# Cross-attention, feed-forward, second attention and routed experts with split fp16 operands

A Trainium2 kernel in raw Bass, and a series of changes to it. Each change is traced through the code, then its result is given.

The kernel keeps 2048 tokens in `X` in SBUF and runs 32 attention steps (eight head groups by four token chunks), then a feed-forward block, then a second attention with eight routed experts, tile by tile. Weights and activations are split into fp16 high and low halves, and `group3` sums three matmul passes per product in PSUM. The tensor engine does projections, scores, transposes and output products in eight banks; the scalar engine writes high halves and exponentials; the vector engine writes low halves, softmax terms and the additions to `X`; Pool splits the weights. SP loads raw pieces, stores split ones in `w_split` and loads them back later. Every hand-over between engines is a counted semaphore, such as `p_lo`, `s_plo`, `y_mm`, `y_add` and `w_lo`.

## The inputs

The reference program's inputs, by name, type and shape:

~~~text
x: float32 [32, 64, 512]
ctx_4096: float32 [32, 64, 512]
L0_xattn_Wq: float32 [512, 4096]
L0_xattn_bq: float32 [4096]
L0_xattn_Wkv: float32 [512, 2048]
L0_xattn_bkv: float32 [2048]
L0_xattn_Wo: float32 [4096, 512]
L0_xattn_bo: float32 [512]
L0_ffn_gate_w: float32 [512, 8]
L0_ffn_up_w: float32 [512, 1024]
L0_ffn_down_w: float32 [1024, 512]
L0_ffn_fc1_w: float32 [512, 256]
L0_ffn_fc2_w: float32 [256, 512]
L0_ffn_expert_w: float32 [256, 256]
L0_ffn_ln_gamma: float32 [512]
L0_ffn_ln_beta: float32 [512]
L1_xattn_wq: float32 [512, 512]
L1_xattn_wk: float32 [128, 512]
L1_xattn_wv: float32 [128, 512]
L1_xattn_wo: float32 [512, 512]
L1_xattn_ln_w: float32 [512]
L1_ffn_W_gate: float32 [512, 8]
L1_ffn_b_gate: float32 [8]
L1_ffn_W_e: float32 [8, 512, 512]
L1_ffn_b_e: float32 [8, 512]
~~~

## The kernel

This version passes the check below. Parts that the changes do not touch are left out, as marked.

~~~python
from contextlib import ExitStack
import concourse.bass as bass
from concourse import mybir
F32 = mybir.dt.float32
F16 = mybir.dt.float16
U32 = mybir.dt.uint32
ACT = mybir.ActivationFunctionType
ALU = mybir.AluOpType
AX = mybir.AxisListType
ds = bass.ds
P = 128
D = 512
KC = D // P
NTOK = 32 * 64
NT = NTOK // P
NC = 4
CH = NTOK // NC
TC = CH // P
BC = CH // 64
NG = 8
HG = 4
HD1 = 16
INT = 1024
LAT = 256
NE = 8
EPS = 1e-5
WS = 64.0
UN = 1.0 / WS
UN2 = UN * UN
PS = 64.0
# ... lines 31 to 33 left out
JOBS = ((UP, 0), (UP, 1), (FC1, 0), (FC1, 1), (UP, 2), (EX, 0), (UP, 3), (EX, 1)) + tuple((UP, m) for m in range(4, 8))
PASSES = ((0, 0), (0, 1), (1, 0))
FIRST = (4, 5, 0, 1, 2, 3)
# ... lines 37 to 40 left out
PIECES = (WQ, UP0, UP1, SMALL, DN0, DN1, FC2KV, WO, 8, 9, 12, 13, 10, 11, 14, 15)
def build(nc, x, ctxT, wB, wX, biasB, bo, gam, bet, lnw, be, bg, w_split, out):
    with ExitStack() as stack:
        def sb(name, cols, dt=F16):
            return stack.enter_context(nc.sbuf_tensor(name, [P, cols], dt))[:, :]
        def sem(name):
            return stack.enter_context(nc.semaphore(name))
        banks = [stack.enter_context(nc.psum_tensor(f"bank{i}", [P, 512], F32))[:, :] for i in range(8)]
        banks16 = [b.bitcast(F16) for b in banks]
        X = sb("X", NT * D, F32).rearrange("p (t d) -> p t d", t=NT)
        CT = sb("CT", NC * 2 * KC * CH).rearrange("p (c s k n) -> p c s k n", c=NC, s=2, k=KC)
# ... lines 52 to 54 left out
        AW = sb("AW", 10240)
# ... lines 56 to 75 left out
        def parts(region, off, k, n):
            return region[:, off:off + 2 * k * n].rearrange("p (s k n) -> p s k n", s=2, k=k)
# ... lines 78 to 80 left out
        XT = R1.rearrange("p (c s k n) -> p c s k n", c=NC, s=2, k=KC)
        GW = 10240
# ... lines 83 to 90 left out
        V = R4[:, 7168:9216].rearrange("p (b s d) -> p b s d", b=BC, s=2)
# ... lines 92 to 157 left out
        def alone(eng, sem_, value):
            eng.wait_ge(sem_, value)
            eng.sem_inc(waits_passed, 1)
        block = stack.enter_context(nc.Block())
        def conv_of_group(g, j):
            return 7 + j if g == 1 else 11 + 5 * (g - 2) + j
        EX0, EXL = 10, 41
        spare_conv = [EX0] + [11 + 10 * i + k for i in range(3) for k in (3, 4, 8, 9)] + [EXL + m for m in range(3)]
        NX = len(spare_conv)
        LAST_CONV = EXL + 3
        @block.sync
        def _(sp):
# ... lines 170 to 199 left out
            def store(x, conv):
                sp.wait_ge(w_lo, conv + 1)
                dst = w_split[ds(x, 1)].rearrange("a p n -> (a p) n") if not isinstance(x, int) else w_split[x]
                sp.dma_start(dst, staged).then_inc(st_out, 16)
# ... lines 204 to 222 left out
            sp.dma_start(R3, be.broadcast_to([P, NE * D])).then_inc(be_in, 16)
            sp.wait_ge(bo_added, NT)
            sp.dma_start(gamb, gam.broadcast_to([P, D])).then_inc(gb_in, 16)
            sp.dma_start(betb, bet.broadcast_to([P, D])).then_inc(gb_in, 16)
# ... lines 227 to 231 left out
            def expert(e):
                ready(8 + e, 0, 2048, R1 if e < 4 else R2, 4096 * (e % 4), 2048, we_in[e])
# ... lines 234 to 262 left out
        def _(pool):
# ... lines 264 to 270 left out
            def split(conv, src, hi, lo, scale=WS, row_scale=None):
                if row_scale is None:
                    g.tensor_scalar(src, src, scale, 1.0, ALU.mult, ALU.mult).then_inc(w_scaled, 1)
                else:
                    for k in range(KC):
                        last = g.tensor_scalar(src[:, k * D:(k + 1) * D], src[:, k * D:(k + 1) * D],
                                               row_scale[:, k:k + 1], scale, ALU.mult, ALU.mult)
                    last.then_inc(w_scaled, 1)
                alone(pool, w_scaled, conv + 1)
                g.tensor_scalar(hi, src, 1.0, 1.0, ALU.mult, ALU.mult).then_inc(w_hi, 1)
                pool.wait_ge(w_hi, conv + 1)
                g.tensor_tensor(lo, src, hi, ALU.subtract).then_inc(w_lo, 1)
            def halves(region, off, total, start=0, n=None):
                n = total if n is None else n
                return region[:, off + start:off + start + n], region[:, off + total + start:off + total + start + n]
            FINE = 512
            def split_fine(conv, src, hi, lo, scale):
                n = src.shape[1]
                cuts = [slice(a, a + FINE) for a in range(0, n, FINE)]
                if scale is None:
                    pool.sem_inc(w_scaled, 1)
# ... lines 292 to 300 left out
                for q in cuts:
                    last = g.tensor_tensor(lo[:, q], src[:, q], hi[:, q], ALU.subtract)
                last.then_inc(w_lo, 1)
            def landed(k):
                pool.wait_ge(raw_in[k % 2], 16 * (k // 2 - 1))
# ... lines 306 to 309 left out
            def group_piece(k, slot, arrivals, par, j):
                alone(pool, raw_in[slot], arrivals * 16)
                off, n = ((0, 2048), (4096, 1024), (6144, 2048))[j]
                hi, lo = halves(R2, GW * par + off, n)
                split(k, raw[:, slot, 0:n], hi, lo)
            def add_bo(c):
                for t in range(c * TC, (c + 1) * TC):
                    pool.wait_ge(n_xn, t + 1)
                    g.tensor_tensor(X[:, t, :], X[:, t, :], bob, ALU.add).then_inc(bo_added, 1)
            pool.wait_ge(id_ready, 2)
            g.memset(V[64:P, :, 1, :], 0.0).then_inc(z_ready, 1)
# ... lines 321 to 337 left out
            def spare_piece(conv, slot, arrivals, stored, row_scale=None):
# ... lines 339 to 343 left out
                    for k in range(KC):
                        last = g.tensor_scalar(src[:, k * D:(k + 1) * D], src[:, k * D:(k + 1) * D],
                                               row_scale[:, k:k + 1], WS, ALU.mult, ALU.mult)
                    last.then_inc(w_scaled, 1)
                if stored is not None:
                    alone(pool, st_out, stored * 16)
                alone(pool, w_scaled, conv + 1)
                g.tensor_scalar(hi, src, 1.0, 1.0, ALU.mult, ALU.mult).then_inc(w_hi, 1)
                pool.wait_ge(w_hi, conv + 1)
                g.tensor_tensor(lo, src, hi, ALU.subtract).then_inc(w_lo, 1)
            for j in range(3):
                group_piece(7 + j, (7 + j) % 2, (7 + j) // 2 - 1, 1, j)
            add_bo(2)
            add_bo(3)
            pool.wait_ge(n_lo, NT)
            spare_piece(EX0, EX0 % 2, EX0 // 2 - 1, None, row_scale=lnwT)
            with pool.Fori(0, 3) as i:
                for par in range(2):
                    pool.wait_ge(y_mm, i * 32 + 16 * (par + 1))
# ... lines 363 to 381 left out
            def add_experts(n):
                for e in range(1, NE):
                    pool.wait_ge(e_rel, n * NE + e + 1)
                    if e > 1:
                        pool.wait_ge(e_acc, n * (NE - 1) + e - 1)
                    g.tensor_tensor(acc, acc, tmp[:, e % 2, :], ALU.add).then_inc(e_acc, 1)
                pool.wait_ge(e_acc, n * (NE - 1) + NE - 1)
                xt = X[:, ds(n, 1), :].rearrange("p a d -> p (a d)")
                g.tensor_tensor(xt, xt, acc, ALU.add).then_inc(x_done, 1)
            add_experts(0)
            with pool.Fori(1, NT) as n:
                add_experts(n)
        def newton(dve, s, k, n, sem_r0, sem_a, sem_a2, sem_b, sem_r):
# ... lines 395 to 399 left out
            dve.wait_ge(sem_a2, n + 1)
            nc.vector.tensor_scalar(a_, b_, -0.5, 1.5, ALU.mult, ALU.add).then_inc(sem_b, 1)
            dve.wait_ge(sem_b, n + 1)
            nc.vector.tensor_tensor(r_, r0, a_, ALU.mult).then_inc(sem_r, 1)
# ... lines 404 to 416 left out
        def chunk_var(dve, c):
# ... lines 418 to 420 left out
            dve.wait_ge(n_mv, c * TC + TC)
            nc.vector.tensor_scalar(croot[:, 0:TC], cmv[:, :, 1], EPS, None, ALU.add).then_inc(n_arg, 1)
        def chunk_root(act, c):
            root(act, croot, TC, c, n_arg, n_ln, n_r0)
        def chunk_newton(dve, c):
            newton(dve, croot, TC, c, n_r0, n_a, n_a2, n_b, n_r)
        def chunk_xn(dve, n, t, xt, buf):
            if t >= 2:
                dve.wait_ge(n_lo, n - 1)
            nc.vector.tensor_scalar(buf[:, t % 2, :], xt, cmv[:, t, 0:1], croot[:, 5 * TC + t:5 * TC + t + 1],
                                    ALU.subtract, ALU.mult).then_inc(n_xn, 1)
        def tile_lo(dve, n, par, src, turned=None):
            dve.wait_ge(n_hi, n + 1)
            w(dve, n_turned, n - 1 if turned is None else turned)
            nc.vector.tensor_tensor(xs[:, par, 1, :], src, xs[:, par, 0, :], ALU.subtract).then_inc(n_lo, 1)
        def tile_hi(act, n, par, src, turned=None):
            act.wait_ge(n_xn, n + 1)
# ... lines 438 to 446 left out
        def tile_store(act, n, bank, dst):
            act.wait_ge(n_turned, n + 1)
            nc.scalar.activation(dst, banks16[bank][:, 0:2 * KC * P].rearrange("p (a n) -> p a n", a=2 * KC),
                                 ACT.Copy).then_inc(n_stored, 1)
        def norm_stats(dve, n, par, xt, rms=False):
            s = stat[:, 16 * par:16 * par + 16]
            nc.vector.bn_stats(s[:, 0:6], xt).then_inc(n_bn, 1)
            alone(dve, n_bn, n + 1)
            nc.vector.bn_aggr(s[:, 6:8], s[:, 0:6]).then_inc(n_mv, 1)
            dve.wait_ge(n_mv, n + 1)
            nc.vector.tensor_scalar(s[:, 8:9], s[:, 7:8], 1.0 + EPS if rms else 1.0, EPS * EPS if rms else EPS,
                                    ALU.mult, ALU.add).then_inc(n_arg, 1)
        def norm_root(act, n, par):
            root(act, stat[:, 16 * par + 8:16 * par + 14], 1, n - 24, n_arg, n_ln, n_r0)
        def norm_apply(dve, n, par, xt, buf):
            s = stat[:, 16 * par:16 * par + 16]
            newton(dve, s[:, 8:14], 1, n - 24, n_r0, n_a, n_a2, n_b, n_r)
            nc.vector.tensor_scalar(buf, xt, s[:, 6:7], s[:, 13:14], ALU.subtract, ALU.mult).then_inc(n_xn, 1)
        def attn_stat(n):
            return n * 2 + 30 if not isinstance(n, int) or n > 1 else 32 + n
        def ffn_stat(n):
            return n * 2 + 35 if not isinstance(n, int) or n < NT - 2 else 48 + n
        def attn_turn(n):
            return n * 2 + 31 if not isinstance(n, int) or n > 0 else 32
# ... lines 471 to 476 left out
        def x_tile(n):
            return X[:, n, :] if isinstance(n, int) else X[:, ds(n, 1), :].rearrange("p a d -> p (a d)")
        @block.tensor
        def _(pe):
            pe.wait_ge(id_ready, 1)
            def group3(dst, pairs, incs, last_needs=None):
                m = len(pairs) * len(PASSES)
                k = 0
                for a, b in pairs:
                    if k == m - len(PASSES) and last_needs is not None:
                        pe.wait_ge(*last_needs)
                    for sa, sb_ in PASSES:
                        last = pe.matmul(dst, a(sa), b(sb_), start=(k == 0), stop=(k == m - 1))
                        k += 1
                if incs is not None:
                    last.then_inc(incs, 1)
                return last
            def b_proj(s, c, par, j, place=None):
                n = s * 6 + (j if place is None else place)
                w(pe, p_lo, n - 1)
                if isinstance(s, int) and 0 < s < NC and j == 4:
                    pe.wait_ge(w_lo, s + 4)
                if j < 5:
                    W_ = WBq[par] if j < 4 else WBkv[par]
                    src = XT if j < 4 else CT
                    cols = slice(j * P, (j + 1) * P) if j < 4 else slice(0, P)
                    group3(banks[j % 2], [(lambda p, k=k: W_[:, p, k, cols], lambda p, k=k: src[:, c, p, k, :])
                                          for k in range(KC)], p_mm)
                else:
                    for t in range(TC):
                        last = group3(banks[1][:, t * P:(t + 1) * P],
                                      [(lambda p, k=k: CT[:, c, p, k, t * P:(t + 1) * P],
                                        lambda p, k=k: WBkv[par][:, p, k, P:2 * P]) for k in range(KC)], None)
                    last.then_inc(p_mm, 1)
            def b_scores(s, hf):
                for blk in range(8):
                    b, hp = 4 * hf + blk // 2, blk % 2
                    last = group3(banks[2 + hf][:, blk * 64:(blk + 1) * 64],
                                  [(lambda p: qT[:, p, b, 2 * hp:2 * hp + 2, :].rearrange("p h l -> p (h l)"),
                                    lambda p: kT[:, p, b * 64:(b + 1) * 64])], None)
                last.then_inc(s_mm, 1)
            def b_turn(s, hf):
                pe.wait_ge(s_plo, s * 2 + hf + 1)
                for blk in range(8):
                    last = pe.transpose(banks16[4 + hf][:, blk * P:(blk + 1) * P],
                                        PPb[:, 8 * hf + blk].rearrange("p s m -> p (s m)"), ident)
                last.then_inc(t_mm, 1)
            def b_pv(s, jb):
                pe.wait_ge(t_ev, s * 2 + jb // 2 + 1)
                if jb == 0:
                    pe.wait_ge(p_lo, s * 6 + 6)
                if jb >= 2:
                    pe.wait_ge(o_lo, s * 4 + jb - 1)
                elif not (isinstance(s, int) and s == 0):
                    pe.wait_ge(y_add, s * 4 + jb - 1)
                out_v = banks[6 + jb % 2].rearrange("p (h b l) -> p h b l", h=HG, b=2)
                for bb in range(2):
                    b = 2 * jb + bb
                    for p in range(2):
                        last = pe.matmul(out_v[:, :, bb, :], V[:, b, p, :],
                                         PTb[:, b * 256:(b + 1) * 256], start=(p == 0), stop=(p == 1))
                last.then_inc(o_mm, 1)
            def b_out(s, par, t):
                pe.wait_ge(o_lo, s * 4 + (3 if t == 0 else 4))
                if t >= 2:
                    pe.wait_ge(y_add, s * 4 + t - 1)
                group3(banks[6 + t % 2], [(lambda p, h=h: oT[:, p, h, t * P:(t + 1) * P],
                                           lambda p, h=h: WBo[par][:, p, h, :]) for h in range(HG)], y_mm)
            def bank_read(c, q):
                kind, m = JOBS[q]
                if kind == UP:
                    pe.wait_ge(u_rel, c * 8 + m + 1)
                else:
                    pe.wait_ge(u_lo, c * 12 + q + 1)
            def ffn_job(c, q):
                kind, m = JOBS[q]
# ... lines 553 to 564 left out
                group3(banks[q % 2], [(lambda p, k=k: wt[:, p, k, m * P:(m + 1) * P], lambda p, k=k: src[:, p, k, :])
                                      for k in range(n)], u_mm)
            def b_step(s, c, par, last, norm=None, split=None):
                def turn(t):
                    if norm is not None:
                        tile_turn(pe, norm + t, t % 2, 2 + t % 2, norm + t - 1)
                pe.wait_ge(p_lo, 6 if isinstance(s, int) and s == 0 else s * 6 + 5)
                b_scores(s, 0)
                b_scores(s, 1)
                def out(t):
                    if not (isinstance(s, int) and s == 0):
                        b_out(s - 1, par if c > 0 else 1 - par, t)
                if last:
                    for t in range(TC):
                        out(t)
                    b_turn(s, 0)
                    b_turn(s, 1)
                    b_pv(s, 0)
                    b_pv(s, 1)
                    turn(0)
                    turn(1)
                    b_pv(s, 2)
                    b_pv(s, 3)
                    b_out(s, par, 0)
                    b_out(s, par, 1)
                    turn(2)
                    turn(3)
                    b_out(s, par, 2)
                    b_out(s, par, 3)
                    pe.wait_ge(n_stored, norm + TC)
                    return
                def proj(j):
                    b_proj(s + 1, (c + 1) % NC, par if c < NC - 1 else 1 - par, j)
                if split is not None:
                    pe.wait_ge(w_lo, split)
                out(0)
                out(1)
                proj(0)
                out(2)
                out(3)
                proj(1)
                proj(2)
                b_turn(s, 0)
                b_turn(s, 1)
                proj(3)
                b_pv(s, 0)
                b_pv(s, 1)
                turn(0)
                turn(1)
                proj(4)
                b_pv(s, 2)
                b_pv(s, 3)
                proj(5)
                turn(2)
                turn(3)
                if norm is not None:
                    pe.wait_ge(n_stored, norm + TC)
            pe.wait_ge(w0_lo, 1)
            pe.wait_ge(ctx_lo, 1)
            pe.wait_ge(z_ready, 1)
            for place, j in enumerate(FIRST):
                if place == 2:
                    for t in range(TC):
                        tile_turn(pe, t, t % 2, 2 + t % 2, t - 1)
# ... lines 629 to 632 left out
                b_proj(0, 0, 0, j, place)
                if place >= 4:
                    for t in (0, 1) if place == 4 else (2, 3):
                        tile_turn(pe, TC + t, t % 2, 2 + t % 2, TC + t - 1)
            pe.wait_ge(n_stored, 2 * TC)
            for s in range(NC):
                b_step(s, s, 0, False, (s + 2) * TC if s < 2 else None, conv_of_group(1, 2) + 1 if s == NC - 1 else None)
            with pe.Fori(0, 3) as i:
                for k in range(8):
                    split = i * 10 + (conv_of_group(2 + k // NC, 2) + 1) if k % NC == NC - 1 else None
                    b_step(i * 8 + (NC + k), k % NC, 1 - k // NC, False, None, split)
            for s in range(28, 32):
                b_step(s, s % NC, 1, s == 31, NT if s == 31 else None)
            def ffn_chunk(c, last):
                for q in range(12):
                    ffn_job(c, q)
                for t in range(TC):
                    if t >= 2:
                        pe.wait_ge(f_y, c * TC + t - 1)
                    bd, bf = (6, 7) if t % 2 == 0 else (2, 3)
                    tt = slice(t * P, (t + 1) * P)
                    if t == 0 and isinstance(c, int):
                        pe.wait_ge(dn_in, 32)
                        pe.wait_ge(fc2_in, 16)
                    if t == 0:
                        pe.wait_ge(u_lo, c * 12 + 11)
                    group3(banks[bd], [(lambda p, k=k: hT[:, p, k, tt], lambda p, k=k: Wdn[:, p, k, :])
                                       for k in range(INT // P)], f_mm, (u_lo, c * 12 + 12) if t == 0 else None)
                    group3(banks[bf], [(lambda p, k=k: eoT[:, p, k, tt], lambda p, k=k: Wfc2[:, p, k, :])
                                       for k in range(2)], f_mm)
                    n = c * TC + NT + TC
                    if last and t == 0:
                        tile_turn(pe, 32, 0, 4, 32)
# ... lines 666 to 675 left out
            def project(n, ctx_t, tt):
                pe.wait_ge(n_stored, attn_turn(n) + 1)
                group3(banks[0], [(lambda p, k=k: tt[:, p, k, :], lambda p, k=k: Wq1[:, p, k, :]) for k in range(KC)], a_q)
                group3(banks[1][:, 0:256], [(lambda p, k=k: ctx_t(p, k), lambda p, k=k: Wkv1[:, p, k, :])
                                            for k in range(KC)], a_kv)
            def turn_q(n):
                pe.wait_ge(a_qlo, n + 1)
                for t in range(16):
                    bank, k = 4 + t // 8, t % 8
                    last = pe.transpose(banks16[bank][:, k * P:(k + 1) * P],
                                        qs[:, 2 * t:2 * t + 2].rearrange("p h s d -> p (h s d)"), ident)
                last.then_inc(a_tq, 1)
            def turn_k(n):
                pe.wait_ge(a_kdup, n + 1)
                for g in range(NG):
                    last = pe.transpose(banks16[6][:, g * P:(g + 1) * P], ks[:, g].rearrange("p j s d -> p (j s d)"), ident)
                last.then_inc(a_tk, 1)
# ... lines 693 to 742 left out
            def expert(n, e, tt):
                if isinstance(n, int) and n == 0:
                    pe.wait_ge(we_in[e], 16)
                if not (isinstance(n, int) and n == 0 and e < 2):
                    pe.wait_ge(e_bias, n * NE + e - 1 if e > 0 else n * NE)
                group3(banks[2 + e % 2], [(lambda p, k=k: tt[:, p, k, :], lambda p, k=k: We[e][:, p, k, :])
                                          for k in range(KC)], e_mm)
            def attn_step(n, buf, ctx_t):
                one, two, more = has(n, 1), has(n, 2), has(n, -1)
                scores(n, 0)
                if two:
                    expert(n - 2, 6, T2[buf])
                scores(n, 1)
                if two:
                    expert(n - 2, 7, T2[buf])
                if one:
                    tile_turn(pe, ffn_stat(n - 1), 0, 7, ffn_turn(n - 1))
                turn_p(n, 0)
                if one:
                    gate(n - 1, T2[1 - buf])
                    expert(n - 1, 0, T2[1 - buf])
                if more and not n_is_first(n):
                    pe.wait_ge(r_lg, n)
                    tile_turn(pe, attn_stat(n + 1), 1, 7, attn_turn(n + 1))
                weigh_v(n, 0)
                if one:
                    expert(n - 1, 1, T2[1 - buf])
                turn_p(n, 1)
                if n_is_first(n):
                    weigh_v(n, 1)
                    tile_turn(pe, attn_stat(1), 1, 7, attn_turn(1))
                if more:
                    project(n + 1, ctx_t, T2[buf])
                else:
                    expert(n - 1, 2, T2[1 - buf])
                if not n_is_first(n):
                    weigh_v(n, 1)
                if one:
                    expert(n - 1, 2 if more else 3, T2[1 - buf])
                if not more:
                    pe.wait_ge(r_lg, n)
                turn_o(n)
                if more:
                    turn_q(n + 1)
                if one:
                    expert(n - 1, 3 if more else 4, T2[1 - buf])
                if more:
                    pe.wait_ge(b_on, n * 2 + 2)
                    turn_k(n + 1)
                output(n)
                if one and more:
                    expert(n - 1, 4, T2[1 - buf])
                if one:
                    expert(n - 1, 5, T2[1 - buf])
            def ctx_tile(n):
                return lambda p, k: CT[:, n // TC, p, k, (n % TC) * P:(n % TC + 1) * P]
            for arrived in (wq_in, wkv_in, wo_in, g1_in):
                pe.wait_ge(arrived, 16)
            project(0, ctx_tile(0), T2[1])
            pe.wait_ge(z_ready, 4)
            turn_q(0)
            turn_k(0)
            for n in range(2):
                attn_step(n, n % 2, ctx_tile(n + 1))
            for e in (6, 7):
                pe.wait_ge(we_in[e], 16)
            with pe.Fori(0, 3) as i:
                for k in range(2, 6):
                    ch, t = (k + 1) // TC, (k + 1) % TC
                    attn_step(i * 4 + k, k % 2, lambda p, kc, ch=ch, t=t: CT[:, ds(i + ch, 1), p, kc, t * P:(t + 1) * P]
                              .rearrange("p a n -> p (a n)"))
            for n in range(NT - 2, NT):
                attn_step(n, n % 2, ctx_tile(n + 1) if n < NT - 1 else None)
            n = NT - 1
            for e in (6, 7):
# ... lines 818 to 823 left out
        def _(act):
# ... lines 825 to 837 left out
            def proj_hi(s, g, j, place=None):
# ... lines 839 to 843 left out
                else:
# ... lines 845 to 849 left out
                    last.then_inc(p_hi, 1)
            def o_part(s, g, jb):
                alone(act, o_mm, s * 4 + jb + 1)
                sc.activation(oT[:, 0, :, jb * P:(jb + 1) * P], banks[6 + jb % 2].rearrange("p (h n) -> p h n", h=HG), ACT.Identity,
                              bias=bias_col(g, 40)).then_inc(o_hi, 1)
            def b_step(s, g, gn, last, norm=None):
                def proj(j):
                    if not last:
                        proj_hi(s + 1, gn, j)
                def hi(t):
                    if norm is not None:
                        tile_hi(act, norm + t, t % 2, xnB[:, t % 2, :])
                def turned_x(t):
                    if norm is not None and norm < NT:
                        x_turned(norm + t, t)
                    elif norm is not None:
                        tile_store(act, norm + t, 2 + t % 2, T1[:, :, :, t * P:(t + 1) * P].rearrange("p s k n -> p (s k) n"))
                def exp(hf):
                    act.wait_ge(s_sub, s * 2 + hf + 1)
                    e = Eb[:, 8 * hf:8 * hf + 8, :]
                    sc.activation(e, e, ACT.Exp, scale=SC0).then_inc(s_exp, 1)
                def phi(hf):
                    act.wait_ge(s_prob, s * 2 + hf + 1)
                    sc.activation(PPb[:, 8 * hf:8 * hf + 8, 0, :], Eb[:, 8 * hf:8 * hf + 8, :], ACT.Copy).then_inc(s_phi, 1)
                def turned(hf):
                    act.wait_ge(t_mm, s * 2 + hf + 1)
                    sc.activation(PTb[:, hf * 1024:(hf + 1) * 1024], banks16[4 + hf], ACT.Copy).then_inc(t_ev, 1)
# ... lines 877 to 890 left out
                    o_part(s, g, 2)
                    o_part(s, g, 3)
                    hi(2)
                    hi(3)
                    turned_x(2)
                    turned_x(3)
                    return
                exp(0)
                exp(1)
                phi(0)
                phi(1)
                proj(0)
                proj(1)
                proj(2)
                turned(0)
                turned(1)
                if norm is not None:
                    chunk_root(act, norm // TC)
                proj(3)
                o_part(s, g, 0)
                o_part(s, g, 1)
                hi(0)
                hi(1)
                proj(4)
                turned_x(0)
                turned_x(1)
                hi(2)
                hi(3)
                o_part(s, g, 2)
                o_part(s, g, 3)
                proj(5)
                turned_x(2)
                turned_x(3)
            def q0_half(h):
                cols = slice(256 * h, 256 * h + 256)
                w0_part(WBq[0][:, 0, :, cols], raw_q0.rearrange("p (k n) -> p k n", k=KC)[:, :, cols])
            tile_hi(act, 0, 0, xnB[:, 0, :])
            tile_hi(act, 1, 1, xnB[:, 1, :])
            act.wait_ge(q0_in, 16)
            q0_half(0)
            act.wait_ge(bias_ready, 1)
# ... lines 932 to 958 left out
            for s in range(28, 32):
                b_step(s, s // NC, (s + 1) // NC, s == 31, NT if s == 31 else None)
            act.wait_ge(y_mm, NG * NC * TC)
            def y_root(n):
                root(act, ystat[:, 8:14], 1, n, y_arg, y_ln, y_r0)
# ... lines 964 to 1008 left out
            def expert(n, e):
                act.wait_ge(e_bias, n * NE + e + 1)
                if e == 0:
                    act.wait_ge(r_mask, n + 1)
                    w(act, x_done, n)
                dst = acc if e == 0 else tmp[:, e % 2, :]
                sc.activation(dst, tmp[:, e % 2, :], ACT.Relu, scale=msk[:, 16 + e:17 + e]).then_inc(e_rel, 1)
# ... lines 1016 to 1122 left out
        def _(dve):
# ... lines 1124 to 1126 left out
            def lo_of(n, t):
                tile_lo(dve, n, t % 2, xnB[:, t % 2, :])
            def w0_rest(n, dst, src, hi):
                dve.wait_ge(w0_hi, n)
                v.scalar_tensor_tensor(out=dst, in0=src, scalar=WS, in1=hi, op0=ALU.mult, op1=ALU.subtract).then_inc(w0_lo, 1)
            w0_rest(1, WBkv[0][:, 1].rearrange("p k n -> p (k n)"), raw_kv0, WBkv[0][:, 0].rearrange("p k n -> p (k n)"))
            dve.wait_ge(ctx_hi, 1)
            v.tensor_tensor(CT[:, 0, 1].rearrange("p k n -> p (k n)"), raw[:, 1, :],
                            CT[:, 0, 0].rearrange("p k n -> p (k n)"), ALU.subtract).then_inc(ctx_lo, 1)
            def q0_rest(h):
                cols = slice(256 * h, 256 * h + 256)
                w0_rest(2 + h, WBq[0][:, 1, :, cols], raw_q0.rearrange("p (k n) -> p k n", k=KC)[:, :, cols],
                        WBq[0][:, 0, :, cols])
# ... lines 1140 to 1151 left out
            def bias_col(g, a):
                return biases[:, ds(g + a, 1)] if not isinstance(g, int) else biases[:, g + a:g + a + 1]
            def lo(dst, src, bias, hi, done):
                v.scalar_tensor_tensor(out=dst, in0=src, scalar=bias, in1=hi, op0=ALU.add, op1=ALU.subtract).then_inc(done, 1)
            def proj_lo(s, g, j, place=None):
                dve.wait_ge(p_hi, s * 6 + (j if place is None else place) + 1)
                if j < 4:
                    lo(qT[:, 1, :, j, :], banks[j % 2].rearrange("p (b l) -> p b l", l=64), bias_col(g * HG, j), qT[:, 0, :, j, :], p_lo)
                elif j == 4:
                    lo(kT[:, 1, :], banks[0], bias_col(g, 32), kT[:, 0, :], p_lo)
                else:
                    vv = banks[1].rearrange("p (t d) -> p t d", t=TC)
                    for odd in range(2):
                        h = slice(64 * odd, 64 * odd + 64)
                        last = v.scalar_tensor_tensor(out=V[0:64, odd:BC:2, 1, :], in0=vv[h], scalar=UN,
                                                      in1=V[h, odd:BC:2, 0, :], op0=ALU.mult, op1=ALU.subtract)
                    last.then_inc(p_lo, 1)
            def b_step(s, c, g, gn, last, norm=None):
                first = None if norm is None else norm % NT
                def stats():
                    if isinstance(s, int) and s == NG * NC - 2:
                        chunk_stats(dve, NC, x_tile)
                    elif norm is not None:
                        if norm < NT:
                            dve.wait_ge(x_in[norm // TC], 16)
                        chunk_stats(dve, norm // TC, lambda t: x_tile(first + t))
                def xnorm(t):
                    if norm is not None:
                        xn_of(norm + t, t, x_tile(first + t))
                def xlo(t):
                    if norm is not None:
                        lo_of(norm + t, t)
                def proj(j):
                    if not last:
                        proj_lo(s + 1, gn, j)
# ... lines 1187 to 1190 left out
                def shift(hf):
                    n = s * 2 + hf + 1
                    S = banks[2 + hf].rearrange("p (k m) -> p k m", m=64)
                    dve.wait_ge(s_mm, n)
                    v.tensor_reduce(smx[:, blocks(hf)], S, AX.X, ALU.max).then_inc(s_max, 1)
                    dve.wait_ge(s_max, n)
                    v.tensor_tensor(Eb[:, blocks(hf), :], S, wide(smx[:, blocks(hf)]), ALU.subtract).then_inc(s_sub, 1)
                def prob(hf):
                    n = s * 2 + hf + 1
                    sums, recs = smx[:, 16 + 8 * hf:24 + 8 * hf], smx[:, 32 + 8 * hf:40 + 8 * hf]
                    dve.wait_ge(s_exp, n)
                    v.tensor_reduce(sums, Eb[:, blocks(hf), :], AX.X, ALU.add).then_inc(s_sum, 1)
                    dve.wait_ge(s_sum, n)
                    v.reciprocal(recs, sums).then_inc(s_rec, 1)
                    dve.wait_ge(s_rec, n)
                    v.scalar_tensor_tensor(out=Eb[:, blocks(hf), :], in0=Eb[:, blocks(hf), :], scalar=PS,
                                           in1=wide(recs), op0=ALU.mult, op1=ALU.mult).then_inc(s_prob, 1)
                def plo(hf):
                    dve.wait_ge(s_phi, s * 2 + hf + 1)
                    v.tensor_tensor(PPb[:, blocks(hf), 1, :], Eb[:, blocks(hf), :], PPb[:, blocks(hf), 0, :],
                                    ALU.subtract).then_inc(s_plo, 1)
                def olo(jb):
                    dve.wait_ge(o_hi, s * 4 + jb + 1)
                    cols = slice(jb * P, (jb + 1) * P)
                    lo(oT[:, 1, :, cols], banks[6 + jb % 2].rearrange("p (h n) -> p h n", h=HG), bias_col(g, 40),
                       oT[:, 0, :, cols], o_lo)
                def add(s, c, t):
                    dve.wait_ge(y_mm, s * 4 + t + 1)
                    if t == 0 and isinstance(s, int) and s < NC:
                        dve.wait_ge(bo_added, (s + 1) * TC)
                    elif t == 0 and c == NC - 1:
                        dve.wait_ge(bo_added, NT)
                    xt = x_tile(c * TC + t)
                    v.scalar_tensor_tensor(out=xt, in0=banks[6 + t % 2], scalar=UN2, in1=xt,
                                           op0=ALU.mult, op1=ALU.add).then_inc(y_add, 1)
                if last:
                    shift(0)
                    add(s - 1, c - 1, 0)
                    shift(1)
                    prob(0)
                    add(s - 1, c - 1, 1)
                    prob(1)
                    plo(0)
# ... lines 1234 to 1245 left out
                    xnorm(3)
                    olo(2)
                    olo(3)
                    add(s, c, 0)
                    xlo(2)
                    xlo(3)
                    for t in range(1, TC):
                        add(s, c, t)
                    return
                def add_last(t):
                    if not (isinstance(s, int) and s == 0):
                        add(s - 1, (c - 1) % NC, t)
                shift(0)
                shift(1)
                prob(0)
                add_last(0)
                prob(1)
                add_last(1)
                plo(0)
                plo(1)
                proj(0)
                add_last(2)
                add_last(3)
                stats()
                proj(1)
                proj(2)
                proj(3)
                if norm is not None:
                    chunk_newton(dve, norm // TC)
                xnorm(0)
                xnorm(1)
                olo(0)
                olo(1)
                xlo(0)
                xlo(1)
                proj(4)
                xnorm(2)
                xnorm(3)
                olo(2)
                olo(3)
                xlo(2)
                xlo(3)
                proj(5)
            dve.wait_ge(bias_ready, 1)
            proj_lo(0, 0, 4, 0)
            q0_rest(1)
            proj_lo(0, 0, 5, 1)
            dve.wait_ge(x_in[1], 16)
            chunk_stats(dve, 1, lambda t: x_tile(TC + t))
            proj_lo(0, 0, 0, 2)
            chunk_newton(dve, 1)
            xn_of(4, 0, x_tile(4))
            xn_of(5, 1, x_tile(5))
# ... lines 1299 to 1312 left out
            for s in range(28, 32):
                b_step(s, s % NC, s // NC, (s + 1) // NC, s == 31, NT if s == 31 else None)
            dve.wait_ge(y_add, 128)
            dve.wait_ge(gb_in, 32)
            def y_stats(n):
# ... lines 1318 to 1321 left out
                dve.wait_ge(y_mv, n + 1)
                v.tensor_scalar(ystat[:, 8:9], ystat[:, 7:8], EPS, None, ALU.add).then_inc(y_arg, 1)
            def y_norm(n):
                newton(dve, ystat[:, 8:14], 1, n, y_r0, y_a, y_a2, y_b, y_r)
                v.tensor_scalar(yn, yn, ystat[:, 6:7], ystat[:, 13:14], ALU.subtract, ALU.mult).then_inc(f_t, 1)
                dve.wait_ge(f_t, n + 1)
                v.tensor_tensor(yn, yn, gamb, ALU.mult).then_inc(f_g, 1)
            def y_add_to_x(n):
                dve.wait_ge(f_g, n + 1)
                v.tensor_tensor(yn, yn, betb, ALU.add).then_inc(f_b, 1)
                dve.wait_ge(f_b, n + 1)
                v.tensor_tensor(x_tile(n), x_tile(n), yn, ALU.add).then_inc(f_add, 1)
            def ffn_chunk(c, last):
                first = isinstance(c, int) and c == 0
                for q, (kind, m) in enumerate(JOBS):
# ... lines 1337 to 1357 left out
                    if kind == UP:
# ... lines 1359 to 1361 left out
                        dve.wait_ge(u_hi, c * 12 + q + 1)
                        v.tensor_tensor(hT[:, 1, m, :], h32, hT[:, 0, m, :], ALU.subtract).then_inc(u_lo, 1)
                    else:
                        dst = xlT if kind == FC1 else eoT
                        dve.wait_ge(u_hi, c * 12 + q + 1)
                        v.scalar_tensor_tensor(out=dst[:, 1, m, :], in0=banks[q % 2], scalar=UN,
                                               in1=dst[:, 0, m, :], op0=ALU.mult, op1=ALU.subtract).then_inc(u_lo, 1)
                m = c * TC + NT + TC
                def xnorm(t):
                    chunk_xn(dve, m + t, t, x_tile(c * TC + TC + t), rel)
                def xlo(t):
                    tile_lo(dve, m + t, t % 2, rel[:, t % 2, :])
                if last:
# ... lines 1375 to 1384 left out
                for t in range(TC):
# ... lines 1386 to 1389 left out
                    dve.wait_ge(f_rt, n + 1)
                    v.scalar_tensor_tensor(out=yn, in0=banks[bd], scalar=UN, in1=h32, op0=ALU.mult, op1=ALU.add).then_inc(f_y, 1)
                    if t == TC - 1:
                        break
# ... lines 1394 to 1404 left out
            def mask_of(n):
                dve.wait_ge(r_mm, n + 1)
                v.scalar_tensor_tensor(out=lgt, in0=banks[7][:, 0:NE], scalar=UN, in1=bgb,
                                       op0=ALU.mult, op1=ALU.add).then_inc(r_lg, 1)
                alone(dve, r_lg, n + 1)
                v.max(m8[:, 0:8], lgt).then_inc(r_top, 1)
# ... lines 1411 to 1419 left out
                w(dve, e_rel, n * NE)
                v.tensor_tensor(msk[:, 16:24], msk[:, 0:8], msk[:, 8:16], ALU.add).then_inc(r_mask, 1)
            def expert(n, e):
                dve.wait_ge(e_mm, n * NE + e + 1)
                if e == 2:
                    dve.wait_ge(e_rel, n * NE + 1)
                elif e > 2:
                    dve.wait_ge(e_acc, n * (NE - 1) + e - 2)
                else:
                    w(dve, e_acc, n * (NE - 1))
                v.scalar_tensor_tensor(out=tmp[:, e % 2, :], in0=banks[2 + e % 2], scalar=UN, in1=beb[:, e, :],
                                       op0=ALU.mult, op1=ALU.add).then_inc(e_bias, 1)
            def q_lo(n):
                dve.wait_ge(a_qhi, n + 1)
# ... lines 1434 to 1551 left out
def kernel(**inputs):
# ... lines 1553 to 1556 left out
    def rows(m, k):
        return m.reshape(k, P, m.shape[1]).transpose(1, 0, 2).reshape(P, -1)
# ... lines 1559 to 1585 left out
    args = [nc.dram_tensor(k, v.shape, mybir.dt.from_np(v.dtype), kind="ExternalInput").ap() for k, v in arrays.items()]
    args.append(nc.dram_tensor("w_split", (len(PIECES), P, 4096), F16, kind="Internal").ap())
    args.append(nc.dram_tensor("out_0", (NTOK, D), F32, kind="ExternalOutput").ap())
# ... lines 1589 to 1592 left out
~~~

## The check

Each version is built for the chip and then run in the instruction-level simulator with its race detector on. The run must end, and the outputs must be finite and agree with the reference within bounds. A version can fail by a data race (a PSUM bank conflict among them), a semaphore race, a deadlock, NaN or inf, wrong values, a read of memory that it has not written, or a refusal by the build. The simulator fills memory that was never written with NaN and refuses most reads of bytes that still belong to an earlier tile.

## Change 1, to the kernel above

~~~diff
--- before.py
+++ after.py
@@ -527,8 +527,6 @@
                     pe.wait_ge(p_lo, s * 6 + 6)
                 if jb >= 2:
                     pe.wait_ge(o_lo, s * 4 + jb - 1)
-                elif not (isinstance(s, int) and s == 0):
-                    pe.wait_ge(y_add, s * 4 + jb - 1)
                 out_v = banks[6 + jb % 2].rearrange("p (h b l) -> p h b l", h=HG, b=2)
                 for bb in range(2):
                     b = 2 * jb + bb
@@ -537,10 +535,10 @@
                                          PTb[:, b * 256:(b + 1) * 256], start=(p == 0), stop=(p == 1))
                 last.then_inc(o_mm, 1)
             def b_out(s, par, t):
-                pe.wait_ge(o_lo, s * 4 + (3 if t == 0 else 4))
+                pe.wait_ge(o_lo, s * 4 + t + 1)
                 if t >= 2:
                     pe.wait_ge(y_add, s * 4 + t - 1)
-                group3(banks[6 + t % 2], [(lambda p, h=h: oT[:, p, h, t * P:(t + 1) * P],
+                group3(banks[4 + t % 2], [(lambda p, h=h: oT[:, p, h, t * P:(t + 1) * P],
                                            lambda p, h=h: WBo[par][:, p, h, :]) for h in range(HG)], y_mm)
             def bank_read(c, q):
                 kind, m = JOBS[q]
@@ -571,12 +569,10 @@
                 pe.wait_ge(p_lo, 6 if isinstance(s, int) and s == 0 else s * 6 + 5)
                 b_scores(s, 0)
                 b_scores(s, 1)
-                def out(t):
-                    if not (isinstance(s, int) and s == 0):
-                        b_out(s - 1, par if c > 0 else 1 - par, t)
                 if last:
                     for t in range(TC):
-                        out(t)
+                        b_out(s - 1, par, t)
+                    pe.wait_ge(y_add, s * 4)
                     b_turn(s, 0)
                     b_turn(s, 1)
                     b_pv(s, 0)
@@ -597,26 +593,23 @@
                     b_proj(s + 1, (c + 1) % NC, par if c < NC - 1 else 1 - par, j)
                 if split is not None:
                     pe.wait_ge(w_lo, split)
-                out(0)
-                out(1)
-                proj(0)
-                out(2)
-                out(3)
-                proj(1)
-                proj(2)
+                for j in range(3):
+                    proj(j)
                 b_turn(s, 0)
                 b_turn(s, 1)
                 proj(3)
                 b_pv(s, 0)
                 b_pv(s, 1)
-                turn(0)
-                turn(1)
                 proj(4)
                 b_pv(s, 2)
                 b_pv(s, 3)
                 proj(5)
-                turn(2)
-                turn(3)
+                for t in range(TC):
+                    if not (isinstance(s, int) and s == NG * NC - 2):
+                        b_out(s, par, t)
+                    if t % 2 == 0:
+                        turn(t)
+                        turn(t + 1)
                 if norm is not None:
                     pe.wait_ge(n_stored, norm + TC)
             pe.wait_ge(w0_lo, 1)
@@ -897,9 +890,9 @@
                     return
                 exp(0)
                 exp(1)
+                proj(0)
                 phi(0)
                 phi(1)
-                proj(0)
                 proj(1)
                 proj(2)
                 turned(0)
@@ -910,15 +903,15 @@
                 o_part(s, g, 0)
                 o_part(s, g, 1)
                 hi(0)
+                proj(4)
                 hi(1)
-                proj(4)
-                turned_x(0)
-                turned_x(1)
-                hi(2)
-                hi(3)
                 o_part(s, g, 2)
                 o_part(s, g, 3)
                 proj(5)
+                turned_x(0)
+                hi(2)
+                turned_x(1)
+                hi(3)
                 turned_x(2)
                 turned_x(3)
             def q0_half(h):
@@ -1216,12 +1209,10 @@
                        oT[:, 0, :, cols], o_lo)
                 def add(s, c, t):
                     dve.wait_ge(y_mm, s * 4 + t + 1)
-                    if t == 0 and isinstance(s, int) and s < NC:
-                        dve.wait_ge(bo_added, (s + 1) * TC)
-                    elif t == 0 and c == NC - 1:
-                        dve.wait_ge(bo_added, NT)
+                    if isinstance(s, int) and s < NC:
+                        dve.wait_ge(bo_added, s * TC + t + 1)
                     xt = x_tile(c * TC + t)
-                    v.scalar_tensor_tensor(out=xt, in0=banks[6 + t % 2], scalar=UN2, in1=xt,
+                    v.scalar_tensor_tensor(out=xt, in0=banks[4 + t % 2], scalar=UN2, in1=xt,
                                            op0=ALU.mult, op1=ALU.add).then_inc(y_add, 1)
                 if last:
                     shift(0)
@@ -1252,22 +1243,18 @@
                     for t in range(1, TC):
                         add(s, c, t)
                     return
-                def add_last(t):
-                    if not (isinstance(s, int) and s == 0):
-                        add(s - 1, (c - 1) % NC, t)
+                    for t in range(TC):
+                        add(s, c, t)
+                    return
                 shift(0)
                 shift(1)
                 prob(0)
-                add_last(0)
+                proj(0)
                 prob(1)
-                add_last(1)
                 plo(0)
                 plo(1)
-                proj(0)
-                add_last(2)
-                add_last(3)
+                proj(1)
                 stats()
-                proj(1)
                 proj(2)
                 proj(3)
                 if norm is not None:
@@ -1276,16 +1263,21 @@
                 xnorm(1)
                 olo(0)
                 olo(1)
+                proj(4)
                 xlo(0)
                 xlo(1)
-                proj(4)
-                xnorm(2)
-                xnorm(3)
                 olo(2)
                 olo(3)
-                xlo(2)
-                xlo(3)
                 proj(5)
+                xnorm(2)
+                for t in range(TC):
+                    if not (isinstance(s, int) and s == NG * NC - 2):
+                        add(s, c, t)
+                    if t == 0:
+                        xlo(2)
+                    if t == 1:
+                        xnorm(3)
+                        xlo(3)
             dve.wait_ge(bias_ready, 1)
             proj_lo(0, 0, 4, 0)
             q0_rest(1)
~~~

The change issues step `s`'s output projection in `b_step(s)` itself, accumulating in banks 4 and 5, drops `b_pv`'s `y_add` wait, and reorders all three engines. Two things are to be checked: whether `add` has finished reading banks 4 and 5 before the next step's `b_turn` writes them, and whether the new order of `turn`, `hi`, `turned_x`, `xlo` and `add` contains no circular wait.

`b_out(s, par, t)` writes `banks[4 + t % 2]`, and `add` reads that bank once `y_mm` is at 4s + t + 1. Adds 2 and 3 stand on the Vector queue ahead of step s + 1's `plo`, whose `s_plo` count `b_turn(s + 1, hf)` waits for. The Trainium skill's PSUM page makes that queue strict FIFO with increments on completion, so both reads are over. Step 30's adds fall in step 31, where `pe.wait_ge(y_add, s * 4)` asks for 124 before `b_turn`. Before `b_out(s, par, 0)`, `b_pv` has waited for `t_ev` at 2s + 2, so the scalar engine's copies out of banks 4 and 5 are over too. Banks 6 and 7 need no `y_add`: `b_out(s, par, 3)` waits for all four `o_lo` before the next `b_pv`.

With `norm` set, PE issues out 0, turns 0 and 1, outs 1 and 2, turns 2 and 3, out 3. `add` 0 needs out 0. `xlo(2)` needs `hi(2)`, which follows `xnorm(2)` and `turned_x(0)`, hence turn 0. `xlo(3)` needs `hi(3)`, behind `xnorm(3)` and turn 1. Of the adds of its own step, out 2 needs only `add` 0, and the `o_lo` it waits for comes from `olo(2)`, ahead of that add. Turns 2 and 3 use tiles whose `xlo` precedes `add` 2, so out 3 and `add` 3 follow. No wait points forward.

Verdict: it passes the check.

Result: the version passed the check.

## Change 2, on top of change 1

~~~diff
--- before.py
+++ after.py
@@ -789,16 +789,14 @@
                     expert(n - 1, 5, T2[1 - buf])
             def ctx_tile(n):
                 return lambda p, k: CT[:, n // TC, p, k, (n % TC) * P:(n % TC + 1) * P]
-            for arrived in (wq_in, wkv_in, wo_in, g1_in):
-                pe.wait_ge(arrived, 16)
+            pe.wait_ge(w_lo, 40)
             project(0, ctx_tile(0), T2[1])
             pe.wait_ge(z_ready, 4)
             turn_q(0)
             turn_k(0)
             for n in range(2):
                 attn_step(n, n % 2, ctx_tile(n + 1))
-            for e in (6, 7):
-                pe.wait_ge(we_in[e], 16)
+            pe.wait_ge(w_lo, 48)
             with pe.Fori(0, 3) as i:
                 for k in range(2, 6):
                     ch, t = (k + 1) // TC, (k + 1) % TC
~~~

The change replaces the tensor engine's waits on `wq_in`, `wkv_in`, `wo_in`, `g1_in` and on `we_in[6]`, `we_in[7]` with waits for `w_lo` at 40 and 48. Two things are to be checked: whether `w_lo` reaches 48 given the conversions counted up to `LAST_CONV`, and whether `w_lo` at 40 implies that the weights `project(0, ...)` and `attn_step` read have landed.

Each conversion that Pool makes adds one to `w_lo`, on Pool's subtraction into `lo`. The list `spare_conv` ends at `EXL + 2` = 43, and `LAST_CONV` is 44. No printed line counts a conversion beyond that, so nothing printed supports a wait for 48. That wait stands behind two `attn_step` calls, however, and `project(0, ctx_tile(0), T2[1])` comes first.

The deleted loop asked `wq_in`, `wkv_in`, `wo_in` and `g1_in` for 16, the full count of one DMA each. `w_lo` says only that Pool has finished split halves. In `store`, SP waits for that same count before it even sends `staged` out to `w_split`; bringing a piece back is a further transfer with its own semaphore. In the attention loop at i = 2, k = 7 PE had already waited for 20 + 18 + 1 = 39, so 40 adds a single conversion.

`project` itself waits for `n_stored` at 33, a scalar-engine count, and then reads `Wq1`. No wait on `wq_in` precedes that read. The first matmul of `project` can read the weight while SP's load is still writing it: a data race.

Verdict: it fails with a data race.

Result: the version failed with a data race.

~~~text
RaceCondition: Single-core race (core 0)
READ(AW) without proper synchronization with prior op WRITE(AW) that updates wq_in to 16, but this READ only waited on wq_in >= 0. The prior op is SDMA packets on HWDGE queue of SP (qSPDynamicHW) engines 0,1,2,3,4,5,6,7,8,9,10,11,12,13,14,15 (#80 on engine 0).
Prior Instruction I-238 :  SP DMACopy out=[dt.float16@AW_set:[[10240, 128], [1, 4096]]] in=[dt.float16@w_split_set:[[4096, 128], [1, 4096]]] queue=qSPDynamicHW mode=Copy oob_is_err=True cce_op=AluOpType.bypass single_packet=False ant_dge_precooked=True  update:S[wq_in]+=16
[cut]
~~~

## Change 3, on top of change 1

~~~diff
--- before.py
+++ after.py
@@ -632,7 +632,7 @@
                 b_step(s, s, 0, False, (s + 2) * TC if s < 2 else None, conv_of_group(1, 2) + 1 if s == NC - 1 else None)
             with pe.Fori(0, 3) as i:
                 for k in range(8):
-                    split = i * 10 + (conv_of_group(2 + k // NC, 2) + 1) if k % NC == NC - 1 else None
+                    split = i * 6 + (conv_of_group(2 + k // NC, 2) + 1) if k % NC == NC - 1 else None
                     b_step(i * 8 + (NC + k), k % NC, 1 - k // NC, False, None, split)
             for s in range(28, 32):
                 b_step(s, s % NC, 1, s == 31, NT if s == 31 else None)
@@ -645,8 +645,7 @@
                     bd, bf = (6, 7) if t % 2 == 0 else (2, 3)
                     tt = slice(t * P, (t + 1) * P)
                     if t == 0 and isinstance(c, int):
-                        pe.wait_ge(dn_in, 32)
-                        pe.wait_ge(fc2_in, 16)
+                        pe.wait_ge(w_lo, 36)
                     if t == 0:
                         pe.wait_ge(u_lo, c * 12 + 11)
                     group3(banks[bd], [(lambda p, k=k: hT[:, p, k, tt], lambda p, k=k: Wdn[:, p, k, :])
~~~

The change lowers the per-iteration stride of the `split` threshold from 10 to 6 and replaces the `dn_in` and `fc2_in` waits in `ffn_chunk` with `w_lo` at 36. Two things are to be checked: whether `w_lo` at `split` covers the next group's pieces for every `i`, and whether `w_lo` at 36 implies that `Wdn` and `Wfc2` have landed.

`conv_of_group(4, j)` is 11 + 5 · 2 + j, so group 4's three pieces are conversions 21, 22 and 23, and all are done when `w_lo` is 24. `group_piece` writes them into `R2` at `GW * par + off`, with par 0 for group 4.

At i = 1, k = 3 PE runs step 15, with par 1 and c = 3. Its `proj(j)` calls `b_proj(16, 0, 0, j)`, which reads group 4's `WBq[0]`. The wait before it is `split` = 6 + 13 + 1 = 20, met when conversion 19 ends. Conversions 20 and 21 may both be outstanding. `b_proj` otherwise waits for `p_lo`, a Vector count. So PE can read `WBq[0]` while Pool's `hi` write of conversion 21 is still to come. At i = 0 the threshold is 14 as needed, so this is the first trip that is short.

`dn_in` at 32 and `fc2_in` at 16 counted DMA arrivals. `w_lo` at 36 counts Pool conversions and says nothing about `Wdn` or `Wfc2` landing. That is a second fault, but `ffn_chunk` runs after all 32 steps, so the race on `R2` is met first.

Verdict: it fails with a data race.

Result: the version failed with a data race.

~~~text
RaceCondition: Single-core race (core 0)
READ(R2) without proper synchronization with prior op WRITE(R2) which is Pool instruction #109, but this READ is only synchronized with Pool instructions through #104.
Prior Instruction I-438 :  PL TensorScalarPtr out=[dt.float16@R2_set:[[21504, 128], [1, 2048]]] in=[dt.float32@R3_set+2048:[[4096, 128], [1, 2048]], 1, 1] op0=AluOpType.mult reverse0=False op1=AluOpType.mult reverse1=False apply_transpose=False is_tensor_scalar_addr=False is_scalar_tensor_tensor=False is_tensor_tensor_scan=False negate_second_output=False  update:S[w_hi]++1
[cut]
~~~

## Change 4, on top of change 1

~~~diff
--- before.py
+++ after.py
@@ -279,7 +279,12 @@
                 alone(pool, w_scaled, conv + 1)
                 g.tensor_scalar(hi, src, 1.0, 1.0, ALU.mult, ALU.mult).then_inc(w_hi, 1)
                 pool.wait_ge(w_hi, conv + 1)
-                g.tensor_tensor(lo, src, hi, ALU.subtract).then_inc(w_lo, 1)
+                rest(src, hi, lo)
+            def rest(src, hi, lo):
+                for a in range(0, src.shape[1], FINE):
+                    q = slice(a, a + FINE)
+                    last = g.tensor_tensor(lo[:, q], src[:, q], hi[:, q], ALU.subtract)
+                last.then_inc(w_lo, 1)
             def halves(region, off, total, start=0, n=None):
                 n = total if n is None else n
                 return region[:, off + start:off + start + n], region[:, off + total + start:off + total + start + n]
@@ -350,7 +355,7 @@
                 alone(pool, w_scaled, conv + 1)
                 g.tensor_scalar(hi, src, 1.0, 1.0, ALU.mult, ALU.mult).then_inc(w_hi, 1)
                 pool.wait_ge(w_hi, conv + 1)
-                g.tensor_tensor(lo, src, hi, ALU.subtract).then_inc(w_lo, 1)
+                rest(src, hi, lo)
             for j in range(3):
                 group_piece(7 + j, (7 + j) % 2, (7 + j) // 2 - 1, 1, j)
             add_bo(2)
~~~

The change has `split` and `spare_piece` compute `lo` through a new helper, `rest`, in slices of `FINE` columns, with one `w_lo` increment on the last slice. Two things are to be checked: whether that increment implies that every earlier slice is complete, and whether `src`, `hi` and `lo` are column-indexed alike at every call, so that the slices cover all of `lo`.

`rest` issues its subtractions on Pool one after another and hangs `then_inc(w_lo, 1)` on the last. The GPSIMD page of the Trainium skill says that a core starts the next instruction when it has finished its share of the current one, and that an instruction completes when all eight cores are done. The last slice's completion therefore covers each core's share of every earlier slice. The slices touch disjoint columns, and `pool.wait_ge(w_hi, conv + 1)` precedes them, so `hi` is complete. The count stays one per conversion, so `conv + 1` in `store` and PE's `split` thresholds keep their meaning.

`group_piece` passes `raw[:, slot, 0:n]` and two `halves` of `R2`, each n columns wide, with n = 2048, 1024 and 2048. In steps of `FINE` = 512 these make 4, 2 and 4 full slices. `spare_piece` indexes `src[:, k * D:(k + 1) * D]` for four k, which is 2048 columns, and its `hi` is filled from `src` element for element. `lo[:, q]`, `src[:, q]` and `hi[:, q]` name the same columns, and no column is left out. `FINE` is assigned before the printed calls run.

Verdict: it passes the check.

Result: the version passed the check.
